# A change to a kernel

A Trainium2 kernel in raw Bass. Each change is traced through the code before it is run; then its result is given, and at the end why.

## The inputs

From the reference program:

~~~python
kernel_name = 'mk_xattn_ffn_d4_seqx_r8_df6a52'
~~~

The reference program's inputs, by name, type and shape:

~~~text
x: float32 [8, 56, 256]
ctx_2048: float32 [8, 1500, 256]
itok_BxS_0_1023: int32 [8, 56]
mask_BxS2_bk0: bool [8, 1500]
mask_BxS2_ff1: float32 [8, 1500]
L0_xattn_W_kvc: float32 [256, 64]
L0_xattn_W_dq: float32 [256, 96]
L0_xattn_W_uq: float32 [96, 2048]
L0_xattn_W_qr: float32 [96, 1024]
L0_xattn_W_uk: float32 [64, 2048]
L0_xattn_W_kr: float32 [64, 64]
L0_xattn_W_uv: float32 [64, 2048]
L0_xattn_W_o: float32 [2048, 256]
L0_ffn_W1: float32 [1024, 256]
L0_ffn_W2: float32 [256, 1024]
L1_ffn_gate_w: float32 [16, 256]
L1_ffn_expert_gate_up: float32 [16, 352, 256]
L1_ffn_expert_down: float32 [16, 256, 176]
L1_ffn_shared_gate_up: float32 [1408, 256]
L1_ffn_shared_down: float32 [256, 704]
L1_ffn_shared_gate_vec: float32 [1, 256]
L2_xattn_Wq: float32 [256, 256]
L2_xattn_bq: float32 [256]
L2_xattn_Wk: float32 [256, 256]
L2_xattn_bk: float32 [256]
L2_xattn_Wv: float32 [256, 256]
L2_xattn_bv: float32 [256]
L2_xattn_Wqf: float32 [64, 16]
L2_xattn_Wkf: float32 [64, 16]
L2_xattn_Wo: float32 [256, 256]
L2_xattn_bo: float32 [256]
L2_ffn_w_gate: float32 [704, 256]
L2_ffn_w_up: float32 [704, 256]
L2_ffn_w_down: float32 [256, 704]
L2_ffn_up_reorder_index: int32 [256]
L2_ffn_down_reorder_index: int32 [704]
L3_xattn_Wq: float32 [256, 2048]
L3_xattn_Wk: float32 [256, 2048]
L3_xattn_Wv: float32 [256, 2048]
L3_xattn_Wo: float32 [2048, 256]
L3_ffn_gate_w: float32 [256, 8]
L3_ffn_w_gate_up: float32 [8, 256, 1024]
L3_ffn_w_down: float32 [8, 512, 256]
L3_ffn_shared_gate_up: float32 [256, 1024]
L3_ffn_shared_down: float32 [512, 256]
~~~

## The kernel

This version passes the check below. Parts that the changes do not touch are left out, as marked.

~~~python
from contextlib import ExitStack
import numpy as np
import concourse.bass as bass
from concourse import mybir
F32 = mybir.dt.float32
BF16 = mybir.dt.bfloat16
I32 = mybir.dt.int32
U32 = mybir.dt.uint32
U8 = mybir.dt.uint8
ACT = mybir.ActivationFunctionType
ALU = mybir.AluOpType
AXIS = mybir.AxisListType
REDUCE = bass.bass_isa.ReduceOp
P = 128
B, S, D = 8, 56, 256
SP = 64
PAIRS = B // 2
T = B * SP
TOK = B * S
DC = D // P
# ... lines 21 to 52 left out
class Core:
# ... lines 54 to 60 left out
        self.ident = sb("ident", [P, P])
# ... lines 62 to 69 left out
        self.psum = ctx.enter_context(nc.psum_tensor("psum", [P, 8, 512], F32))
        self.stage_sems = []
        self.const_ready = self.sem("const_ready")
        self.dve_step = self.sem("dve_step")
# ... lines 74 to 119 left out
    def first_context_hi(self, act):
        act.sem_inc(self.t_hi_ready, AHEAD)
        act.wait_ge(self.memory_t_in[0], DMA)
        for c in range(DC):
            act.copy(self.t_parts[0][:, c, :], self.ctx_t[:, 0, c, :]).then_inc(self.t_hi_ready, 1)
        act.wait_ge(self.memory_w_in, 5 * DMA)
        for full, hi, _lo in self.memory_w_splits():
            act.copy(hi, full).then_inc(self.memory_w_hi, 1)
# ... lines 128 to 150 left out
    def new_norm(self, turned=True):
# ... lines 152 to 158 left out
    def row_stats(self, dve, link, a):
# ... lines 160 to 165 left out
        dve.tensor_scalar(self.var_eps[:, 2 * a:2 * a + 2], self.mean_var[:, 2 * a:2 * a + 2, 1], EPS, None,
                          ALU.add).then_inc(self.ln_stats, 1)
# ... lines 168 to 178 left out
    def keep_busy(self, pe, n, bank=5):
        for _ in range(n):
            pe.matmul(self.psum[:, bank, :], self.idle[:, 0:P], self.idle[:, :], start=True, stop=True)
# ... lines 182 to 218 left out
H, HD = 16, 128
KVC, QC, R = 64, 96, 64
WIN = 9
GQ = 14
GROUPS = S // GQ
GR = GQ * WIN
HH = H // 2
ROW0 = GQ * HH
def window_attention(core):
    nc, dram, ps = core.nc, core.dram, core.psum
    k_ln = core.new_norm()
    dve0, Z = core.dve_n, AHEAD
    scale = 1.0 / float(np.sqrt(np.float32(HD + R)))
    ctx = ExitStack()
    with ctx:
# ... lines 234 to 245 left out
        w_o = sb("w_o", [P, H, D])
# ... lines 247 to 270 left out
        vals = sb("vals", [GR, 2, GROUPS, KVC])
# ... lines 272 to 277 left out
        lat = sb("lat", [P, HH, T])
# ... lines 279 to 311 left out
        lat_ready = sem("w_lat_ready")
        out_mm = sem("w_out_mm")
# ... lines 314 to 320 left out
        def _(sp):
            sp.dma_start(core.ident[:, :], dram["c_ident"]).then_inc(core.const_ready, DMA)
# ... lines 323 to 332 left out
            for dst, src in ((w_uv_t, "w_uv_t"), (w_o, "w_o")):
                sp.dma_start(dst[:, :, :], dram[src]).then_inc(out_in, DMA)
        @block.gpsimd
        def _(pool):
# ... lines 337 to 349 left out
            pool.wait_ge(q_rot, 2 * HH)
            pool.wait_ge(q_abs, 1 + 2 * HH)
# ... lines 352 to 359 left out
        def _(pe):
# ... lines 361 to 384 left out
            for j in range(HH):
# ... lines 386 to 388 left out
                bank = 3 * (j % 2)
                pe.matmul(packed(ps[:, bank, 0:TOK]), w_abs[:, j * P:(j + 1) * P], lq, start=True, stop=True)
                for k in range(2):
                    ins = pe.matmul(packed(ps[:, bank + 1 + k, 0:TOK]), w_qr[:, k, j * P:(j + 1) * P], lq,
                                    start=True, stop=True)
                ins.then_inc(q_mm, 1)
            def value_output(a):
                if a:
                    pe.wait_ge(comp_ready, 4)
                for j in range(4 * a, 4 * a + 4):
                    for k in range(2):
                        ins = pe.matmul(ps[k * KVC:(k + 1) * KVC, 6 + j // 2 % 2, (j % 2) * D:(j % 2 + 1) * D],
                                        w_uv_t[:, j + k * HH, :], w_o[:, j + k * HH, :], start=True, stop=True)
                ins.then_inc(comp_mm, 1)
            def turn_rows(b):
# ... lines 404 to 408 left out
                for c, done in ((2, 0), (0, 1), (1, 2)):
                    if done and b >= 3:
                        pe.wait_ge(prob_t_ready, Z + 2 * (b - 3) + done)
                    for g in range(GROUPS):
                        ins = pe.transpose(ps[:, c, g * GR:(g + 1) * GR], got[:, b % 2, g, c * P:(c + 1) * P],
                                           core.ident[0:GR, 0:GR])
# ... lines 415 to 426 left out
            def turn_keys(b):
                if b >= B:
                    return
                for g in range(GROUPS):
                    ins = pe.transpose(ps[0:GR, 2, g * P:(g + 1) * P], keys[:, b % 2, g * GR:(g + 1) * GR],
                                       core.ident[:, :])
                ins.then_inc(val_mm, 1)
            def score(b):
# ... lines 435 to 439 left out
                for k in range(2):
                    for g in range(GROUPS):
                        ins = pe.matmul(ps[0:ROW0, 5 + k, g * GR:(g + 1) * GR],
                                        q_now[:, b % 2, g, k * HH:(k + 1) * HH, :].rearrange("p h q -> p (h q)"),
                                        keys[:, b % 2, g * GR:(g + 1) * GR], start=True, stop=True)
                ins.then_inc(score_mm, 1)
            def turn_probs(b):
                pe.wait_ge(normed, Z + b + 1)
                for k in range(2):
                    for g in range(GROUPS):
                        ins = pe.transpose(ps[0:GR, k, g * ROW0:(g + 1) * ROW0], prob[:, k, g * GR:(g + 1) * GR],
                                           core.ident[0:ROW0, 0:ROW0])
                    ins.then_inc(prob_turned, 1)
            def mix(b):
                pe.wait_ge(val_ready, Z + b + 1)
                pe.wait_ge(lat_ready, Z + b)
                pe.wait_ge(prob_t_ready, Z + 2 * b + 2)
                for g in range(GROUPS):
                    at = slice(g * ROW0, (g + 1) * ROW0)
                    for k in range(2):
# ... lines 460 to 471 stand in the diff
            pe.wait_ge(q_rot, 2 * HH)
            pe.wait_ge(q_abs, 1 + 2 * HH)
            turn_rows(0)
# ... lines 475 to 480 left out
            turn_keys(0)
            turn_rows(2)
            for b in range(B):
# ... lines 484 to 495 stand in the diff
        def _(act):
            load_rows(act, 0)
            for dst, src in ((w_uq_t, "w_uq_t"), (w_uk_t, "w_uk_t")):
# ... lines 499 to 503 left out
            act.copy(w_abs[:, :], ps[0:QC, 3:5, :].rearrange("p a n -> p (a n)")).then_inc(comp_ready, 1)
            act.wait_ge(q_mm, 1)
            act.copy(q_lat[:, :], ps[0:QC, 7, :]).then_inc(q_abs, 1)
            act.wait_ge(comp_mm, 2)
            act.copy(w_key[:, :, KVC:P], ps[:, 6, 0:2 * P].rearrange("p (c k) -> p c k", c=2)[:, :, 0:R]) \
                .then_inc(comp_ready, 1)
            act.copy(w_key_sw[:, :, :], ps[:, 6, 0:2 * P].rearrange("p (c k) -> p c k", c=2)[:, :, R:P]) \
                .then_inc(comp_ready, 1)
            for j in range(HH):
                act.wait_ge(q_mm, 2 + j)
                for k in range(2):
                    act.copy(q_cat[0:KVC, :, 2 * j + k, :],
                             ps[k * KVC:(k + 1) * KVC, 3 * (j % 2), 0:TOK]
                             .rearrange("p (n q) -> p n q", q=GQ)).then_inc(q_abs, 1)
            def value_output(a):
                act.wait_ge(comp_mm, 3 + a)
                act.copy(w_vo[:, 4 * a:4 * a + 4, :].rearrange("p j n -> p (j n)"),
                         ps[:, 6:8, :].rearrange("p a n -> p (a n)")).then_inc(comp_ready, 1)
            def turned_rows(b):
# ... lines 523 to 526 left out
                for c in range(2):
                    act.copy(got_t[:, c, :], ps[:, c, 0:gt]).then_inc(got_t_ready, 1)
            def latent_keys(b):
# ... lines 530 to 533 left out
                act.copy(keys[0:KVC, b % 2, :], ps[0:KVC, 3, 0:gt]).then_inc(key_latent, 1)
            def values(b):
# ... lines 536 to 539 left out
                act.copy(vals[:, b % 2, :, :],
# ... lines 541 to 551 left out
            def turned_probs(b):
                for k in range(2):
                    act.wait_ge(prob_turned, Z + 2 * b + k + 1)
                    act.wait_ge(lat_mm, Z + b)
                    act.copy(prob_t[:, k, :], ps[0:GR, k, 0:GROUPS * ROW0]).then_inc(prob_t_ready, 1)
# ... lines 557 to 571 left out
        def _(dve):
            link = InOrder(dve, core.dve_step, dve0)
            for x in (key_ready, score_sb, maxed, normed, lat_ready):
# ... lines 575 to 585 left out
            link(dve.tensor_scalar(row_f[:, :], seg_k[:, :], win_k[:, 0:1], 0.0, ALU.add, ALU.max))
            link(dve.tensor_scalar(row_c[:, :], row_f[:, :], float(LK - 1), None, ALU.min))
            dve.tensor_tensor(rows_at[:, :], row_c[:, :], seq_row[:, :], ALU.add).then_inc(rows_known, 1)
            n_g = B * GROUPS
            link(dve.tensor_tensor(kid[:, :, :], seg_r[:, :].unsqueeze(2).to_broadcast([ROW0, n_g, WIN]),
                                   win_r[:, :].unsqueeze(1).to_broadcast([ROW0, n_g, WIN]), ALU.add))
# ... lines 592 to 594 left out
            link(dve.tensor_tensor(mask[:, :, :].rearrange("p n (q w) -> p n q w", w=WIN),
                                   diag[:, :].rearrange("p (q w) -> p q w", w=WIN).unsqueeze(1)
                                   .to_broadcast([ROW0, n_g, GQ, WIN]),
                                   outside[:, :, :].unsqueeze(2).to_broadcast([ROW0, n_g, GQ, WIN]), ALU.add))
            dve.wait_ge(query_in, DMA * 2)
            for j in range(HH):
                bank = 3 * (j % 2)
                dve.wait_ge(q_mm, 2 + j)
                link(dve.tensor_tensor(packed(rope_a[:, :]), packed(ps[:, bank + 1, 0:TOK]),
                                       rope_q[:, 0:1, :].to_broadcast([P, B, S]), ALU.mult))
                link(dve.tensor_tensor(packed(rope_b[:, :]), packed(ps[:, bank + 2, 0:TOK]),
                                       rope_q[:, 1:2, :].to_broadcast([P, B, S]), ALU.mult))
                for k in range(2):
                    r = slice(k * R, (k + 1) * R)
                    dve.tensor_tensor(q_cat[KVC:P, :, 2 * j + k, :],
                                      rope_a[r, :].rearrange("p (n q) -> p n q", q=GQ),
                                      rope_b[r, :].rearrange("p (n q) -> p n q", q=GQ), ALU.add) \
# ... lines 612 to 619 left out
            def rotary_keys(b):
# ... lines 621 to 628 left out
                dve.tensor_tensor(keys[KVC:P, b % 2, :], keys[KVC:P, b % 2, :], key_sin[KVC:P, :], ALU.add) \
                    .then_inc(key_ready, 1)
            def scored(b):
# ... lines 632 to 636 left out
                dve.scalar_tensor_tensor(scores[:, b % 2, :, :], ps[0:ROW0, 5:7, 0:gt], scale,
                                         mask[:, b * GROUPS:(b + 1) * GROUPS, :].rearrange("p g r -> p (g r)")
                                         .unsqueeze(1).to_broadcast([ROW0, 2, gt]),
                                         ALU.mult, ALU.add).then_inc(score_sb, 1)
# ... lines 641 to 650 left out
            def mixed(b):
                dve.wait_ge(lat_mm, Z + b + 1)
                dst = lat[:, :, b * SP:b * SP + S].rearrange("p j (g q) -> p g j q", g=GROUPS)
                dve.tensor_copy(dst, ps[:, 7, 0:GROUPS * ROW0].rearrange("p (g j q) -> p g j q", g=GROUPS, q=GQ)) \
                    .then_inc(lat_ready, 1)
# ... lines 656 to 667 left out
            for a in range(2):
                dve.wait_ge(out_mm, a + 1)
                link(dve.tensor_tensor(core.x_rows[:, 2 * a:2 * a + 2, :].rearrange("p i d -> p (i d)"),
                                       core.x_rows[:, 2 * a:2 * a + 2, :].rearrange("p i d -> p (i d)"),
                                       ps[:, 3 + a, :], ALU.add))
# ... lines 673 to 675 left out
        core.freed = (out_mm, 2)
FF0 = 1024
FT0 = FF0 // P
# ... lines 679 to 681 left out
def lookup_ffn(core):
    nc, dram, ps = core.nc, core.dram, core.psum
# ... lines 684 to 686 left out
    with ctx:
# ... lines 688 to 690 left out
        w2 = sb("f_w2", [P, FT0, D])
        tenths = sb("f_tenths", [P, 2, TOK])
        act_t = sb("f_act_t", [P, FT0, T])
        sem = core.sem
        w1_in, w2_in, up_mm, rounded, acted, out_mm = (sem("f_" + n) for n in
                                               ("w1_in", "w2_in", "up_mm", "rounded", "acted", "out_mm"))
# ... lines 697 to 707 left out
        def _(pe):
# ... lines 709 to 711 left out
            for f in range(FT0):
                if f >= 4:
                    pe.wait_ge(rounded, f - 3)
                for c in range(DC):
# ... lines 716 to 725 stand in the diff
                if i % 2:
                    ins.then_inc(out_mm, 1)
        @block.scalar
        def _(act):
            core.ln_scalar(act, k_ln)
            for f in range(FT0):
                act.wait_ge(rounded, f + 1)
                act.activation(unpad(act_t[:, f, :]), packed(tenths[:, f % 2, :]), ACT.Gelu_apprx_tanh,
                               scale=STEP).then_inc(acted, 1)
            core.first_context_hi(act)
        @block.vector
        def _(dve):
            link = InOrder(dve, core.dve_step, dve0)
            link(dve.memset(act_t[:, :, :], 0.0))
            for f in range(FT0):
                dve.wait_ge(up_mm, f + 1)
                if f >= 2:
                    dve.wait_ge(acted, f - 1)
                t = tenths[:, f % 2, :]
                link(dve.tensor_scalar(t, ps[:, 2 + f % 4, 0:TOK], 1.0 / STEP, QMIN, ALU.mult, ALU.max))
                link(dve.tensor_scalar(t, t, QMAX, ROUND, ALU.min, ALU.add))
                dve.tensor_scalar(t, t, ROUND, None, ALU.subtract).then_inc(rounded, 1)
            core.first_context_lo(dve)
            for a in range(2):
                dve.wait_ge(out_mm, a + 1)
                rows = core.x_rows[:, 2 * a:2 * a + 2, :].rearrange("p i d -> p (i d)")
                link(dve.tensor_tensor(rows, rows, ps[:, (7, 0)[a], :], ALU.add))
# ... lines 753 to 755 left out
        core.freed = (out_mm, 2)
NH2, HD2, FD2 = 16, 16, 64
HP = NH2 // 2
# ... lines 759 to 764 left out
FG = 512
# ... lines 766 to 770 left out
def memory_attention_and_features(core):
    nc, dram, ps = core.nc, core.dram, core.psum
    k_ln = core.new_norm()
    dve0, pool0, Z = core.dve_n, core.pool_n, AHEAD
    fp8 = core.fp8_weights
    ctx = ExitStack()
    with ctx:
# ... lines 778 to 802 left out
        v_now = sb("v_now", [KP, 2, 2, HP, VW])
# ... lines 804 to 806 left out
        names = ("r_in", "mask_in", "scored", "q_staged",
                 "score_mm", "maxed", "mask_read", "exped", "turned", "turned_sb", "out_mm", "added",
                 "kt_mm", "k_hi_ready", "k_lo_ready", "v_mm", "v_sb",
                 "feat_mm", "feat_act", "key_summed", "sum_mm", "sum_sb", "sum_turned", "sum_kept")
        (r_in, mask_in, scored, q_staged,
         score_mm, maxed, mask_read, exped, turned, turned_sb, out_mm, added,
# ... lines 813 to 822 left out
        def _(sp):
# ... lines 824 to 830 left out
            with sp.Fori(1, PAIRS) as n:
# ... lines 832 to 840 left out
                sp.wait_ge(out_mm, Z + n)
# ... lines 842 to 858 left out
        def _(pe):
            for s in (score_mm, turned, out_mm, kt_mm, v_mm, feat_mm, sum_mm, sum_turned):
# ... lines 861 to 877 left out
            def turn_probs(n):
                pe.wait_ge(exped, Z + n + 1)
                pe.wait_ge(feat_act, Z + 2 * KT * (2 * n + 1) - 4)
                for u in range(3):
                    if u == 2:
                        pe.wait_ge(turned_sb, Z + 3 * n + 1)
                    for x in range(4):
                        t = 4 * u + x
                        ins = pe.transpose(ps[0:KP, u % 2, x * P:(x + 1) * P], prob[:, t * KP:(t + 1) * KP],
                                           core.ident[:, :])
                    ins.then_inc(turned, 1)
            def mix(n):
                pe.wait_ge(turned_sb, Z + 3 * n + 3)
# ... lines 891 to 895 left out
                ins.then_inc(out_mm, 1)
# ... lines 897 to 996 left out
        def _(act):
            for s in (exped, turned_sb, k_hi_ready, v_sb, feat_act, sum_sb):
                act.sem_inc(s, Z)
            def split_context(b, n, k):
                act.wait_ge(v_mm, Z + ROUNDS * b)
                act.wait_ge(t_in[k], DMA * (n + 1))
                for c in range(DC):
                    act.copy(t_hi[:, c, :], ctx_t[:, k, c, :]).then_inc(t_hi_ready, 1)
# ... lines 1005 to 1013 left out
            def rounds(b):
                for u in range(ROUNDS):
# ... lines 1016 to 1023 left out
                    for x in range(2):
                        act.wait_ge(feat_mm, Z + KT * b + 2 * u + x + 1)
                        for h in range(2):
                            act.activation(feat[:, u % 2, x, h, :], ps[0:KP, bank_of(u, 2 * x + h), :], ACT.Relu) \
# ... lines 1028 to 1030 left out
            def turned_probs(n):
                for u in range(3):
                    act.wait_ge(turned, Z + 3 * n + u + 1)
                    act.copy(prob_t[:, 4 * u:4 * u + 4, :].rearrange("p t q -> p (t q)"),
                             ps[0:KP, u % 2, :]).then_inc(turned_sb, 1)
            def keep_sums(b):
                act.wait_ge(sum_mm, Z + (ROUNDS + 1) * (b + 1))
                act.wait_ge(sum_turned, Z + b)
                act.copy(sums_sb[:, :], ps[:, 7, :]).then_inc(sum_sb, 1)
# ... lines 1040 to 1052 left out
        def _(dve):
# ... lines 1054 to 1061 left out
            def mask_scores(n):
# ... lines 1063 to 1069 left out
                dve.wait_ge(turned, Z + 3 * n)
                dve.scalar_tensor_tensor(prob[:, :].rearrange("p (m n) -> p m n", m=3), ps[:, 0:3, 0:KN],
                                         1.0 / 16.0, mask_add.rearrange("p (m n) -> p m n", m=3),
                                         ALU.mult, ALU.add).then_inc(scored, 1)
# ... lines 1074 to 1076 left out
            def add_out(n):
# ... lines 1078 to 1080 left out
                dve.wait_ge(out_mm, Z + n + 1)
                row = core.x_rows[:, n, :]
                dve.scalar_tensor_tensor(row, ps[:, 2, 0:D], inv[:, 0:1], row,
                                         ALU.mult, ALU.add).then_inc(added, 1)
# ... lines 1085 to 1112 left out
            def sequence(b, each_tile=None):
                dve.wait_ge(key_summed, Z + KT * b)
                link(dve.tensor_copy(mask_now[:, :], mask2[:, b, :]))
                for e in range(6):
                    dve.wait_ge(k_hi_ready, Z + 6 * b + e + 1)
                    at = slice((e % 3) * KN, (e % 3 + 1) * KN)
                    dve.scalar_tensor_tensor(k_lo[:, e // 3, at], ps[:, 4 + e % 3, 0:KN],
                                             b_k[:, e // 3:e // 3 + 1], k_hi[:, e // 3, at].bitcast(F32),
                                             ALU.add, ALU.subtract).then_inc(k_lo_ready, 1)
# ... lines 1122 to 1125 left out
                for u in range(ROUNDS):
# ... lines 1127 to 1132 left out
                    for x in range(2):
# ... lines 1134 to 1139 left out
                        else:
                            dve.wait_ge(key_summed, Z + KT * b + t + x)
                            dve.scalar_tensor_tensor(feat_sum[:, :, :], feat[:, u % 2, x, :, :],
                                                     mask_now[:, t + x:t + x + 1], feat_sum[:, :, :],
                                                     ALU.mult, ALU.add).then_inc(key_summed, 1)
# ... lines 1145 to 1154 left out
                elif n + 1 < PAIRS:
                    mask_scores(n + 1)
            for a in range(2):
                core.norm_rows(dve, k_ln + 1, a)
# ... lines 1159 to 1164 stand in the diff
    dve0 = core.dve_n
    ctx = ExitStack()
    with ctx:
        def sb(name, shape, dt=F32):
            return ctx.enter_context(nc.sbuf_tensor("l_" + name, shape, dt))
        w_q = sb("w_q", [P, DC, D])
        w_o = sb("w_o", [P, DC, D])
        w_qf = sb("w_qf", [P, FG])
# ... lines 1173 to 1175 left out
        q_t = sb("q_t", [P, 2, T])
        feat_t = sb("feat_t", [P, HP, T])
        den = sb("den", [P, PAIRS, NH2])
        vals = sb("vals", [P, PAIRS, D])
        bias = sb("bias", [P, PAIRS, D])
        vals_t = sb("vals_t", [P, DC, T])
        sem = core.sem
        wq_in, w_in, q_mm, q_sb, feat_mm, feat_even, feat_odd, att_mm, divided, turned, turned_sb, out_mm = (sem("l_" + n) for n in (
            "wq_in", "weights_in", "q_mm", "q_sb", "feat_mm", "feat_even", "feat_odd", "att_mm", "divided", "turned", "turned_sb",
            "out_mm"))
        loads = ((w_qf[:, :], "l_w_qf"), (w_o[:, :, :], "l_w_o"))
# ... lines 1187 to 1198 left out
        @block.gpsimd
        def _(pool):
            core.ln_pool(pool, k_ln)
# ... lines 1202 to 1208 stand in the diff
            for g in range(2):
                for c in range(DC):
                    ins = pe.matmul(ps[:, 2 + g, :], w_q[:, c, g * P:(g + 1) * P], core.xn_cols[:, c, :],
                                    start=(c == 0), stop=(c == DC - 1))
                ins.then_inc(q_mm, 1)
            pe.wait_ge(w_in, n_in)
            for p in range(HP):
# ... lines 1216 to 1247 stand in the diff
            core.ln_scalar(act, k_ln)
            act.wait_ge(wq_in, 2 * DMA)
            for g in range(2):
                act.wait_ge(q_mm, g + 1)
                act.activation(q_t[:, g, :], ps[:, 2 + g, :], ACT.Identity, bias=b_q[:, g:g + 1]) \
# ... lines 1253 to 1262 stand in the diff
            link = InOrder(dve, core.dve_step, dve0)
# ... lines 1264 to 1270 stand in the diff
                row = vals[:, i, :].rearrange("p (h e) -> p h e", e=HD2)
                bias_row = bias[:, i, :].rearrange("p (h e) -> p h e", e=HD2)
                each = den[:, i, :].rearrange("p (h k) -> p h k", k=2)
                link(dve.tensor_copy(each, got[:, :, 2 * HD2:BW]))
                link(dve.tensor_tensor(bias_row, b_v[:, :].rearrange("p (h e) -> p h e", e=HD2),
                                       den[:, i, :].unsqueeze(2).to_broadcast([P, NH2, HD2]), ALU.mult))
                link(dve.tensor_tensor(vals[:, i, :].rearrange("p (h e) -> p h e", h=HP),
                                       bias[:, i, :].rearrange("p (h e) -> p h e", h=HP),
                                       got[:, :, 0:2 * HD2], ALU.add))
                link(dve.tensor_scalar(den[:, i, :], den[:, i, :], 1e-8, None, ALU.add))
                link(dve.reciprocal(den[:, i, :], den[:, i, :]))
                dve.tensor_tensor(row, row, den[:, i, :].unsqueeze(2).to_broadcast([P, NH2, HD2]),
                                  ALU.mult).then_inc(divided, 1)
            for i in range(PAIRS):
                link(dve.tensor_tensor(core.x_rows[:, i, :], core.x_rows[:, i, :], b_o[:, :], ALU.add))
            for a in range(2):
                dve.wait_ge(out_mm, a + 1)
                rows = core.x_rows[:, 2 * a:2 * a + 2, :].rearrange("p i d -> p (i d)")
                link(dve.tensor_tensor(rows, rows, ps[:, a, :], ALU.add))
                core.row_stats(dve, link, a)
                if a:
                    dve.wait_ge(core.ln_rows, PAIRS * (k_ln + 1) + 2)
                    link(dve.tensor_reduce(core.row_peak[:, 0:2], core.xn_rows[:, 0:2, :], AXIS.X, ALU.max,
                                           apply_absolute_value=True))
                core.norm_rows(dve, k_ln + 1, a)
            core.dve_n = link.n
        core.freed = (out_mm, 2)
# ... lines 1298 to 1308 left out
class Fp8Weights:
    def __init__(self, core, ctx):
        def sb(name, shape, dt=F32):
            return ctx.enter_context(core.nc.sbuf_tensor("q_" + name, shape, dt))
        self.core = core
        self.order = sb("order", [P, FT2], I32)
        self.rows = sb("w_rows", [P, 2, FT2, D])
# ... lines 1316 to 1322 left out
        core = self.core
        sp.dma_start(self.order[:, :], core.dram["q_order"]).then_inc(core.fp8_order_in, DMA)
        sp.dma_start(self.down[:, :, :], core.dram["q_w_down"]).then_inc(core.fp8_down_in, DMA)
    def gather(self, pool):
        core = self.core
        pool.wait_ge(core.fp8_order_in, DMA)
        for k, src in enumerate(("q_w_gate", "q_w_up")):
            for f in range(FT2):
                pool.indirect_dma_start(self.rows[:, k, f, :], None, core.dram[src],
                                        bass.IndirectOffsetOnAxis(ap=self.order[:, f:f + 1], axis=0)) \
                    .then_inc(core.fp8_rows_in, DMA)
    def tile(self, n):
        if n < 2 * FT2:
            return self.rows[:, n // FT2, n % FT2, :], self.rows_hi[:, n // FT2, n % FT2, :]
# ... lines 1337 to 1347 left out
    def round(self, pool, link, n):
        core = self.core
# ... lines 1350 to 1353 left out
        link(pool.tensor_tensor(w, w, unit, ALU.add))
# ... lines 1355 to 1358 left out
def quantised_ffn(core):
    nc, dram, ps = core.nc, core.dram, core.psum
    k_ln = core.new_norm(turned=False)
    dve0, pool0 = core.dve_n, core.pool_n
    ctx = ExitStack()
    with ctx:
# ... lines 1365 to 1367 left out
        w_parts = (fp8.rows_hi[:, :, :, :].bitcast(F32), fp8.rows[:, :, :, :])
# ... lines 1369 to 1390 left out
        (w_turned, w_cols_ready, peak_known, peak_all, x_quant, x_turned,
         x_cols_ready, up_mm, silued, hid_ready, peak2_known, peak2_all, hid_quant,
         scales_known, scaled_once, hid_scaled, hid_turned, hid_cols_ready,
         out_mm, row_scales) = (sem("q_" + n) for n in (
            "w_turned", "w_cols_ready", "peak_known", "peak_all",
            "x_quant", "x_turned", "x_cols_ready", "up_mm", "silued", "hid_ready", "peak2_known", "peak2_all",
            "hid_quant", "scales_known", "scaled_once", "hid_scaled", "hid_turned", "hid_cols_ready", "out_mm", "row_scales"))
# ... lines 1398 to 1405 left out
        def _(pe):
            def peaks_by_row(bank, known, turned):
                pe.wait_ge(known, 1)
                pe.transpose(ps[:, bank, 0:P], spread[:, :], core.ident[:, :]).then_inc(turned, 1)
            n = 0
            pe.wait_ge(core.fp8_rounded, FP8_TILES)
            for k in range(2):
                for f in range(FT2):
                    if n >= 6:
                        pe.wait_ge(w_cols_ready, n - 5)
                    for m, part in enumerate(w_parts):
                        for c in range(DC):
                            ins = pe.transpose(ps[:, 2 + n % 6, m * D + c * P:m * D + (c + 1) * P],
                                               part[:, k, f, c * P:(c + 1) * P], core.ident[:, :])
                    ins.then_inc(w_turned, 1)
                    n += 1
            for f in range(FT2):
# ... lines 1423 to 1426 left out
                for m, part in enumerate(wd_parts):
                    for c in range(DC):
                        ins = pe.transpose(ps[0:w, 2 + n % 6, m * D + c * P:m * D + (c + 1) * P],
# ... lines 1430 to 1436 stand in the diff
                    for c in range(DC):
                        ins = pe.transpose(ps[:, h, (2 * c + i % 2) * P:(2 * c + i % 2 + 1) * P],
                                           xq[:, i, c * P:(c + 1) * P], core.ident[:, :])
# ... lines 1440 to 1442 left out
            for i in range(PAIRS):
# ... lines 1444 to 1453 left out
                                                xq_cols[:, c, i * P:(i + 1) * P],
                                                w_cols[:, m, k, c, a * half:(a + 1) * half],
                                                start=(c == 0 and m == 0), stop=(c == DC - 1 and m == 1))
# ... lines 1457 to 1463 stand in the diff
                    pe.wait_ge(hid_cols_ready, 2 * (i - 1))
                for f in range(FT2):
                    w = min(P, FF2 - f * P)
                    ins = pe.transpose(ps[0:w, 2 * (i % 2) + f // 4, (f % 4) * P:(f % 4 + 1) * P],
                                       hid[:, i, f * P:f * P + w], core.ident[:, :])
                ins.then_inc(hid_turned, 1)
            turn_hid(0)
            for i in range(PAIRS):
# ... lines 1472 to 1474 left out
                for f in range(FT2):
                    w = min(P, FF2 - f * P)
                    for m in range(2):
                        ins = pe.matmul(ps[:, 6 + i // 2, (i % 2) * D:(i % 2 + 1) * D], hid_cols[0:w, i % 2, f, :],
                                        wd_cols[0:w, m, f, :], start=(f == 0 and m == 0),
# ... lines 1480 to 1486 stand in the diff
            for k in range(2):
                for f in range(FT2):
                    act.wait_ge(w_turned, n + 1)
                    act.copy(w_cols[:, :, k, :, f * P:(f + 1) * P],
# ... lines 1491 to 1493 left out
            for f in range(FT2):
                w = min(P, FF2 - f * P)
                act.wait_ge(w_turned, n + 1)
                act.copy(wd_cols[0:w, :, f, :], ps[0:w, 2 + n % 6, :].rearrange("p (m d) -> p m d", m=2)) \
                    .then_inc(w_cols_ready, 1)
                n += 1
            for h in range(2):
                act.wait_ge(x_turned, h + 1)
                act.copy(xq_cols[:, :, 2 * h * P:(2 * h + 2) * P],
# ... lines 1503 to 1518 left out
            for i in range(PAIRS):
# ... lines 1520 to 1523 left out
                act.copy(hid_cols[:, i % 2, 0:4, :].rearrange("p f n -> p (f n)"), ps[:, b, :]) \
                    .then_inc(hid_cols_ready, 1)
                act.copy(hid_cols[:, i % 2, 4, :], ps[:, b + 1, 0:P]).then_inc(core.act_step, 1)
                act.copy(hid_cols[0:FF2 % P, i % 2, 5, :], ps[0:FF2 % P, b + 1, P:2 * P]) \
                    .then_inc(hid_cols_ready, 1)
        @block.vector
        def _(dve):
# ... lines 1531 to 1535 left out
            def global_scale(rows_peak, g, known, turned, bank):
                link(dve.tensor_reduce(g[:, 0:1], rows_peak[:, :], AXIS.X, ALU.max))
                dve.tensor_copy(spread[:, :], g[:, 0:1].to_broadcast([P, P])).then_inc(known, 1)
                dve.wait_ge(turned, 1)
                link(dve.tensor_reduce(g[:, 1:2], ps[:, bank, 0:P], AXIS.X, ALU.max))
# ... lines 1541 to 1547 left out
            for h in range(2):
                rows = slice(2 * h, 2 * h + 2)
# ... lines 1550 to 1553 left out
                exponents(xq[:, rows, :], x_unit[:, rows, :])
                link(dve.tensor_tensor(xq[:, rows, :], xq[:, rows, :], x_unit[:, rows, :], ALU.add))
# ... lines 1556 to 1573 left out
            for i in range(PAIRS):
# ... lines 1575 to 1580 left out
                link(dve.tensor_tensor(hid[:, i, :], hid[:, i, :], unit[:, :], ALU.add))
# ... lines 1582 to 1584 left out
            for i in range(PAIRS):
                dve.wait_ge(out_mm, i // 2 + 1)
                row = core.x_rows[:, i, :]
                ins = dve.scalar_tensor_tensor(row, ps[:, 6 + i // 2, (i % 2) * D:(i % 2 + 1) * D],
                                               hid_scale[:, i:i + 1], row, ALU.mult, ALU.add)
# ... lines 1590 to 1594 left out
        core.freed = (out_mm, 2)
RT = H * S // P
WS = 4
def full_attention(core):
    nc, dram, ps = core.nc, core.dram, core.psum
    k_ln = core.new_norm()
    dve0, Z = core.dve_n, AHEAD
    ctx = ExitStack()
    with ctx:
# ... lines 1604 to 1634 left out
        names = ("first_in", "raw_in", "t_hi_ready", "t_lo_ready", "r_hi_ready", "r_lo_ready", "head_mm",
                 "x_lo_ready", "w_hi_ready", "w_lo_ready", "head_hi_ready", "head_lo_ready",
                 "fold_mm", "fold_sb", "q_staged", "q_hi_ready", "q_lo_ready", "score_mm", "maxed", "exped", "turned",
                 "p_hi_ready", "p_lo_ready", "mix_mm", "mix_sb", "mix_turned", "mix_kept", "v_mm", "v_hi_ready", "v_lo_ready", "mixed_hi_ready", "mixed_lo_ready",
                 "out_mm", "half_mm",
                 "cleared")
        (first_in, raw_in, t_hi_ready, t_lo_ready, r_hi_ready, r_lo_ready, head_mm,
         x_lo_ready, w_hi_ready, w_lo_ready, head_hi_ready, head_lo_ready,
         fold_mm, fold_sb, q_staged, q_hi_ready, q_lo_ready, score_mm, maxed, exped, turned,
         p_hi_ready, p_lo_ready, mix_mm, mix_sb, mix_turned, mix_kept, v_mm, v_hi_ready, v_lo_ready, mixed_hi_ready, mixed_lo_ready,
         out_mm, half_mm,
# ... lines 1646 to 1705 left out
            with pool.Fori(1, PAIRS) as i:
                for x in range(2 * RT):
                    stage(i, x)
        @block.tensor
# ... lines 1710 to 1718 stand in the diff
                pe.wait_ge(head_lo_ready, Z + n - 1)
                for c in range(DC):
                    for m, (wt, x) in enumerate(split(w_parts, x_parts)):
                        ins = pe.matmul(packed(ps[:, 2 + s % 2, 0:TOK]), wt[:, s, c * P:(c + 1) * P],
# ... lines 1723 to 1756 left out
            def turn_mixed(n, x):
                pe.wait_ge(mix_sb, Z + n + 1)
                for c in range(DC):
                    ins = pe.transpose(ps[:, 6 + x % 2, D + c * P:D + (c + 1) * P],
                                       mixed[:, x % 2, c * P:(c + 1) * P], core.ident[:, :])
# ... lines 1762 to 1773 left out
            def turn_probs(n, x):
                pe.wait_ge(exped, Z + n + 1)
                for u in range(3):
                    for y in range(4):
                        t = 4 * u + y
                        ins = pe.transpose(ps[0:KP, 3 * (x % 2) + u, y * P:(y + 1) * P],
                                           prob[:, x % 2, t * KP:(t + 1) * KP], core.ident[:, :])
                    ins.then_inc(turned, 1)
# ... lines 1782 to 1822 left out
            def output(n, s):
                pe.wait_ge(v_lo_ready, Z + n + 1)
                pe.wait_ge(w_lo_ready, Z + H + n + 1)
                for t in range(PAIRS):
                    for v, wt in split(head_parts, w_parts):
                        ins = pe.matmul(ps[:, t // 2, (t % 2) * D:(t % 2 + 1) * D],
                                        v[:, s % 2, t * P:(t + 1) * P], wt[:, s, D:2 * D],
                                        start=False, stop=False, skip_group_check=True)
                    if t == 1:
                        ins.then_inc(half_mm, 1)
                ins.then_inc(out_mm, 1)
            for n in range(H):
                value(n, n % WS)
# ... lines 1836 to 1842 stand in the diff
                      mix_kept):
                act.sem_inc(x, Z - 2 if x is t_hi_ready else Z)
            def split_turned(b, s, c):
                act.wait_ge(raw_in, DMA * 2 * b)
                act.wait_ge(score_mm, Z + RT * (b - 1))
                act.copy(t_hi[:, s, c, :], raw_t[:, c, :]).then_inc(t_hi_ready, 1)
            def split_quarter(k):
                act.wait_ge(first_in, DMA * WS)
                part = slice(k % 2 * LK // 2, (k % 2 + 1) * LK // 2)
                act.copy(t_hi[:, 0, k // 2, part], raw_t[:, k // 2, part]).then_inc(t_hi_ready, 1)
            def split_rows(b, u):
                act.wait_ge(raw_in, DMA * (2 * b + 1))
                act.wait_ge(mix_mm, Z + 3 * (RT * b - 1) + u + 1)
                act.copy(r_hi[:, 4 * u:4 * u + 4, :], raw_r[:, 4 * u:4 * u + 4, :]).then_inc(r_hi_ready, 1)
            def split_weights(n, i, s):
                act.wait_ge(w_in[s], DMA * (i + 1))
                act.wait_ge(fold_mm, Z + n - WS + 1)
                act.copy(w_hi[:, s, :], w[:, s, :]).then_inc(w_hi_ready, 1)
            split_weights(0, 0, 0)
            core.ln_scalar(act, k_ln, x_hi)
            def queries(n, s):
                act.wait_ge(head_mm, Z + n + 1)
                act.wait_ge(fold_mm, Z + n - 1)
                act.copy(head_hi[:, s % 2, 0:TOK], ps[:, 2 + s % 2, 0:TOK]).then_inc(head_hi_ready, 1)
            def split_queries(n, x):
                act.wait_ge(q_staged, Z + n + 1)
                act.wait_ge(score_mm, Z + n - 1)
                act.copy(q_hi[:, x % 2, :, :], q_tile[:, x % 2, :, :]).then_inc(q_hi_ready, 1)
# ... lines 1871 to 1886 left out
            def exp(n, x):
                act.wait_ge(maxed, Z + n + 1)
                act.wait_ge(turned, Z + 3 * (n - 1))
# ... lines 1890 to 1893 left out
            def keep_mixed(i, x, n):
                act.wait_ge(mix_turned, Z + n + 1)
                act.copy(query_tile(i, x), ps[:, 6 + x % 2, D:2 * D].rearrange("p (c n) -> p c n", c=DC)) \
                    .then_inc(mix_kept, 1)
            def attention(i, first=False, last=False):
                for x in range(2 * RT):
                    n = i * 2 * RT + x
                    b, r = x // RT, x % RT
                    for u in range(3):
                        act.wait_ge(turned, Z + 3 * n + u + 1)
                        act.wait_ge(mix_mm, Z + 3 * n + u - 2)
                        act.copy(p_hi[:, 4 * u:4 * u + 4, :].rearrange("p t n -> p (t n)"),
# ... lines 1906 to 1928 left out
            def split_outputs(n):
                s = n % WS
                act.wait_ge(w_in[s], DMA * (turns + n // WS + 1))
                act.wait_ge(out_mm, Z + n - WS + 1)
                act.copy(w_hi[:, s, :], w[:, s, :]).then_inc(w_hi_ready, 1)
                act.wait_ge(mix_kept, Z + B * RT)
                act.wait_ge(v_mm, Z + n - 1)
                act.copy(mixed_hi[:, s % 2, :, :].rearrange("p c (b q) -> p c b q", b=B),
# ... lines 1937 to 1939 left out
            for n in range(H):
                act.wait_ge(v_mm, Z + n + 1)
                act.wait_ge(out_mm, Z + n - 1)
                act.copy(unpad(head_hi[:, n % 2, :]), packed(ps[:, 2 + n % 2, 0:TOK])).then_inc(v_hi_ready, 1)
# ... lines 1944 to 1946 left out
        def _(dve):
# ... lines 1948 to 2077 left out
            for a, done in enumerate((half_mm, out_mm)):
                dve.wait_ge(done, (Z if a else 0) + H)
                rows = core.x_rows[:, 2 * a:2 * a + 2, :].rearrange("p i d -> p (i d)")
                link(dve.tensor_tensor(rows, rows, ps[:, a, :], ALU.add))
# ... lines 2082 to 2085 left out
        core.freed = (out_mm, Z + H)
# ... lines 2087 to 2089 left out
def moe(core, tag, experts, top_k, tiles, shared_gate, per_owner, more_stages):
    nc, dram, ps = core.nc, core.dram, core.psum
# ... lines 2092 to 2094 left out
    nl = experts + int(shared_gate)
    ctx = ExitStack()
    with ctx:
# ... lines 2098 to 2101 left out
        before = sb("before", [P, experts, experts])
# ... lines 2103 to 2150 left out
        def _(pool):
            core.ln_pool(pool, k_ln)
            if shared_gate:
# ... lines 2154 to 2159 left out
        def _(pe):
# ... lines 2161 to 2195 left out
            def turn_out():
                for c in range(DC):
                    pe.wait_ge(cols_sb, c + 1)
                    for t in range(PAIRS):
                        ins = pe.transpose(ps[:, 2 + t // 2, t % 2 * D + c * P:t % 2 * D + (c + 1) * P],
                                           out_cols[:, c, t * P:(t + 1) * P], core.ident[:, :])
# ... lines 2202 to 2208 left out
            for t in range(PAIRS):
                ins = pe.transpose(ps[0:ne, 7, t * P:(t + 1) * P], combine[:, t, :], core.ident[:, :])
# ... lines 2211 to 2218 left out
            with hinted_loop(pe, 1, turns) as i:
                for s in range(SLOTS):
                    n = i * SLOTS + s
                    up(n, s)
                    if s % per_owner == 0:
                        owner(n, s)
# ... lines 2225 to 2232 stand in the diff
            for c in range(DC):
                act.wait_ge(core.ln_cols, core.cols_ready(k_ln))
                act.copy(x_hi[:, c, :], core.xn_cols[:, c, :]).then_inc(x_hi_ready, 1)
            def split_weights(n, i, s):
# ... lines 2237 to 2239 left out
                act.copy(w_hi[:, s, :], w[:, s, :]).then_inc(w_hi_ready, 1)
# ... lines 2241 to 2245 left out
            if shared_gate:
# ... lines 2247 to 2252 left out
            def hidden(n, s, first=False):
# ... lines 2254 to 2256 left out
                act.copy(hid_hi[:, s % 2, :], hid[:, s % 2, :]).then_inc(hid_hi_ready, 1)
# ... lines 2258 to 2262 left out
            act.copy(comb[0:ne, :], ps[0:ne, 7, :]).then_inc(comb_hi_ready, 1)
# ... lines 2264 to 2281 left out
            act.copy(unpad(out_cols[:, 0, :]), packed(ps[:, 0, 0:TOK])).then_inc(cols_sb, 1)
        @block.vector
        def _(dve):
# ... lines 2285 to 2315 left out
            link(dve.tensor_reduce(rank[:, :, :], g4, AXIS.X, ALU.add))
# ... lines 2317 to 2319 left out
            link(dve.tensor_reduce(total[:, :], prob[:, :, :], AXIS.X, ALU.add))
            link(dve.reciprocal(total[:, :], total[:, :]))
            if shared_gate:
                dve.wait_ge(exped, 2)
                link(dve.tensor_scalar(sig[:, :], sig[:, :], 1.0, None, ALU.add))
# ... lines 2325 to 2358 left out
            for a in range(2):
                dve.wait_ge(out_turned, a + 1)
                rows = core.x_rows[:, 2 * a:2 * a + 2, :].rearrange("p i d -> p (i d)")
                link(dve.tensor_tensor(rows, rows, ps[:, 2 + a, :], ALU.add))
# ... lines 2363 to 2368 left out
        core.freed = (out_turned, 2)
# ... lines 2370 to 2373 left out
def moe_1(core):
    moe(core, "m1_", E1, K1, TILES1, shared_gate=True, per_owner=1, more_stages=True)
def moe_3(core):
    moe(core, "m3_", E3, K3, TILES3, shared_gate=False, per_owner=SLOTS, more_stages=False)
# ... lines 2378 to 2386 left out
def layouts(a):
# ... lines 2388 to 2390 left out
    out["seg_r"] = np.tile(seg.transpose(2, 0, 1).reshape(GQ, B * GROUPS), (HH, 1))
# ... lines 2392 to 2395 left out
    own = np.tile(np.arange(GQ), HH)[:, None] == np.repeat(np.arange(GQ), WIN)[None, :]
# ... lines 2397 to 2475 left out
        core = Core(nc, ctx, dram)
# ... lines 2477 to 2505 left out
~~~

## The check

Each version is built for the chip and then run in the instruction-level simulator with its race detector on. The run must end, and the outputs must be finite and agree with the reference within bounds. A version can fail by a data race, a semaphore race, a deadlock, NaN or inf, wrong values, a read of memory that it has not written, or a refusal by the build. The simulator fills memory that was never written with NaN and refuses most reads of bytes that still belong to an earlier tile.

## Change 1, to the kernel above

~~~diff
--- before.py
+++ after.py
@@ -460,12 +460,13 @@
                         ins = pe.matmul(ps[k * KVC:(k + 1) * KVC, 7, at], vals[:, b % 2, g, :], prob_t[:, k, at],
                                         start=True, stop=True)
                 ins.then_inc(lat_mm, 1)
-            def output(i):
-                pe.wait_ge(lat_ready, Z + 2 * i + 2)
-                for j in range(HH):
+            def output(i, heads=range(HH)):
+                if heads[0] == 0:
+                    pe.wait_ge(lat_ready, Z + 2 * i + 2)
+                for j in heads:
                     ins = pe.matmul(ps[:, 3 + i // 2, (i % 2) * D:(i % 2 + 1) * D], lat[:, j, i * P:(i + 1) * P],
                                     w_vo[:, j, :], start=(j == 0), stop=(j == HH - 1))
-                if i % 2:
+                if i % 2 and heads[-1] == HH - 1:
                     ins.then_inc(out_mm, 1)
             pe.wait_ge(out_in, DMA * 2)
             value_output(0)
@@ -484,12 +485,15 @@
                 score(b + 1)
                 project(b + 2)
                 turn_keys(b + 1)
-                if b >= B - 2:
-                    output(b - (B - 2))
+                if b == B - 2:
+                    output(0, range(HH - 4))
                 if b == B - 1:
-                    output(2)
+                    output(1)
+                    output(2, range(HH - 4))
                 turn_probs(b)
                 turn_rows(b + 3)
+                if b >= B - 2:
+                    output((0, 2)[b - (B - 2)], range(HH - 4, HH))
                 mix(b)
             output(3)
         @block.scalar
@@ -716,10 +720,11 @@
                     ins = pe.matmul(packed(ps[:, 2 + f % 4, 0:TOK]), w1[:, c, f * P:(f + 1) * P], core.tok(c),
                                     start=(c == 0), stop=(c == DC - 1))
                 ins.then_inc(up_mm, 1)
-            pe.wait_ge(acted, FT0)
             pe.wait_ge(w2_in, DMA)
             for i in range(PAIRS):
                 for f in range(FT0):
+                    if i == 0:
+                        pe.wait_ge(acted, f + 1)
                     ins = pe.matmul(ps[:, (7, 0)[i // 2], (i % 2) * D:(i % 2 + 1) * D],
                                     act_t[:, f, i * P:(i + 1) * P], w2[:, f, :],
                                     start=(f == 0), stop=(f == FT0 - 1))
@@ -1159,6 +1164,7 @@
             keep_kv(B - 1)
             core.dve_n = link.n
         core.freed = (sum_turned, Z + B)
+FEAT_BANK = (0, 4, 5, 6, 7, 1, 2, 3)
 def linear_attention(core):
     nc, dram, ps = core.nc, core.dram, core.psum
     k_ln = core.new_norm()
@@ -1202,7 +1208,6 @@
         @block.tensor
         def _(pe):
             pe.wait_ge(core.retired, 1)
-            core.keep_busy(pe, 11)
             core.ln_tensor(pe, k_ln)
             pe.wait_ge(core.ln_cols, core.cols_ready(k_ln))
             pe.wait_ge(wq_in, 2 * DMA)
@@ -1216,32 +1221,31 @@
                 if p % 4 == 0:
                     pe.wait_ge(q_sb, p // 4 + 1)
                 r = slice((p % 4) * QUAD, (p % 4 + 1) * QUAD)
-                pe.matmul(ps[:, (4 + p) % 8, :], w_qf[r, (p % 4) * P:(p % 4 + 1) * P], q_t[r, p // 4, :],
+                pe.matmul(ps[:, FEAT_BANK[p], :], w_qf[r, (p % 4) * P:(p % 4 + 1) * P], q_t[r, p // 4, :],
                           start=True, stop=True).then_inc(feat_mm, 1)
-            pe.wait_ge(feat_even, HP // 2)
-            pe.wait_ge(feat_odd, HP // 2)
             for b in range(B):
                 for p in range(HP):
+                    if b == 0:
+                        pe.wait_ge(feat_odd if p % 2 else feat_even, p // 2 + 1)
                     ins = pe.matmul(ps[(b % 2) * SP:(b % 2 + 1) * SP, b // 2, p * BW:(p + 1) * BW],
                                     feat_t[:, p, b * SP:(b + 1) * SP], core.kv_sums[:, b, p, :],
                                     start=True, stop=True)
                 if b % 2:
                     ins.then_inc(att_mm, 1)
-            for i in range(PAIRS):
-                pe.wait_ge(divided, i + 1)
-                for c in range(DC):
-                    ins = pe.transpose(ps[:, 4 + c, i * P:(i + 1) * P], vals[:, i, c * P:(c + 1) * P],
-                                       core.ident[:, :])
-            ins.then_inc(turned, 1)
-            pe.wait_ge(turned_sb, DC)
-            for i in range(PAIRS):
-                for c in range(DC):
-                    ins = pe.matmul(ps[:, i // 2, (i % 2) * D:(i % 2 + 1) * D],
-                                    vals_t[:, c, i * P:(i + 1) * P], w_o[:, c, :],
-                                    start=(c == 0), stop=(c == DC - 1))
-                if i % 2:
-                    ins.then_inc(out_mm, 1)
-            core.keep_busy(pe, 8)
+            for a in range(2):
+                for i in (2 * a, 2 * a + 1):
+                    pe.wait_ge(divided, i + 1)
+                    for c in range(DC):
+                        ins = pe.transpose(ps[:, 4 + a, (2 * c + i % 2) * P:(2 * c + i % 2 + 1) * P],
+                                           vals[:, i, c * P:(c + 1) * P], core.ident[:, :])
+                ins.then_inc(turned, 1)
+                pe.wait_ge(turned_sb, a + 1)
+                for i in (2 * a, 2 * a + 1):
+                    for c in range(DC):
+                        ins = pe.matmul(ps[:, a, (i % 2) * D:(i % 2 + 1) * D],
+                                        vals_t[:, c, i * P:(i + 1) * P], w_o[:, c, :],
+                                        start=(c == 0), stop=(c == DC - 1))
+                ins.then_inc(out_mm, 1)
         @block.scalar
         def _(act):
             act.wait_ge(core.retired, 1)
@@ -1253,10 +1257,11 @@
                     .then_inc(q_sb, 1)
             for p in range(0, HP, 2):
                 act.wait_ge(feat_mm, p + 1)
-                act.activation(feat_t[:, p, :], ps[:, (4 + p) % 8, :], ACT.Relu).then_inc(feat_even, 1)
-            act.wait_ge(turned, 1)
-            for c in range(DC):
-                act.copy(vals_t[:, c, :], ps[:, 4 + c, :]).then_inc(turned_sb, 1)
+                act.activation(feat_t[:, p, :], ps[:, FEAT_BANK[p], :], ACT.Relu).then_inc(feat_even, 1)
+            for a in range(2):
+                act.wait_ge(turned, a + 1)
+                act.copy(vals_t[:, :, 2 * a * P:(2 * a + 2) * P],
+                         ps[:, 4 + a, :].rearrange("p (c n) -> p c n", c=DC)).then_inc(turned_sb, 1)
         @block.vector
         def _(dve):
             dve.wait_ge(core.retired, 1)
@@ -1264,7 +1269,7 @@
             dve.wait_ge(w_in, n_in)
             for p in range(1, HP, 2):
                 dve.wait_ge(feat_mm, p + 1)
-                dve.tensor_scalar(feat_t[:, p, :], ps[:, (4 + p) % 8, :], 0.0, None, ALU.max).then_inc(feat_odd, 1)
+                dve.tensor_scalar(feat_t[:, p, :], ps[:, FEAT_BANK[p], :], 0.0, None, ALU.max).then_inc(feat_odd, 1)
             for i in range(PAIRS):
                 dve.wait_ge(att_mm, i + 1)
                 got = ps[:, i, 0:HP * BW].rearrange("p (h w) -> p h w", w=BW)
@@ -1430,7 +1435,6 @@
                                            part[:, c, f * P:f * P + w], core.ident[:, :])
                 ins.then_inc(w_turned, 1)
                 n += 1
-            core.keep_busy(pe, 2, bank=0)
             def turn_x(h):
                 for i in (2 * h, 2 * h + 1):
                     pe.wait_ge(x_quant, i + 1)
@@ -1457,7 +1461,6 @@
                 ins.then_inc(up_mm, 1)
             pe.wait_ge(hid_ready, PAIRS)
             peaks_by_row(2, peak2_known, peak2_all)
-            core.keep_busy(pe, 22)
             def turn_hid(i):
                 pe.wait_ge(hid_quant, i + 1)
                 if i >= 2:
@@ -1480,7 +1483,6 @@
                                         stop=(f == FT2 - 1 and m == 1))
                 if i % 2:
                     ins.then_inc(out_mm, 1)
-            core.keep_busy(pe, 8)
         @block.scalar
         def _(act):
             n = 0
@@ -1710,9 +1712,7 @@
         def _(pe):
             for x in (head_mm, fold_mm, score_mm, turned, mix_mm, mix_turned, v_mm, out_mm):
                 pe.sem_inc(x, Z)
-            core.keep_busy(pe, 12)
             core.ln_tensor(pe, k_ln)
-            core.keep_busy(pe, 10)
             pe.wait_ge(x_lo_ready, Z + 2)
             def head(n, s):
                 pe.wait_ge(w_lo_ready, Z + n + 1)
@@ -1836,7 +1836,6 @@
                 if n:
                     output(n - 1, (n - 1) % WS)
             output(H - 1, WS - 1)
-            core.keep_busy(pe, 14)
         @block.scalar
         def _(act):
             for x in (w_hi_ready, head_hi_ready, v_hi_ready, exped, q_hi_ready, t_hi_ready, r_hi_ready, p_hi_ready,
@@ -2225,8 +2224,6 @@
                     down(n - 1, (s - 1) % SLOTS)
             down(tiles - 1, SLOTS - 1, last=True)
             turn_out()
-            if shared_gate:
-                core.keep_busy(pe, 8)
         @block.scalar
         def _(act):
             core.ln_scalar(act, k_ln)
~~~

### Trace

1. Hunks in order.
- Window attention `output(i, heads)`: banks 3 and 4, `lat`, `w_vo`, `lat_ready`, `out_mm`.
- Window attention loop: output 0 and output 2 are each issued in two halves around `turn_probs` and `turn_rows`.
- `lookup_ffn`: the `acted` wait moves into the `i == 0` loop; bank 7, `act_t`.
- `FEAT_BANK` replaces `(4 + p) % 8` in PE, ScalarE and VectorE; banks 0 to 7.
- Linear attention: `feat_even`/`feat_odd` waits go per `p` at `b == 0`. The tail is split by `a`; banks 4, 5, 0, 1; `turned`, `turned_sb`, `out_mm`.
- `keep_busy` is removed at nine places; bank 5 (once bank 0), reads `idle`.

2. Window halves, by hand. HH = 8, B = 8. At b = 6, `output(0, range(4))` has `heads[0]` = 0, waits `lat_ready` Z+2 and issues j = 0..3 into bank 3 columns 0:256, with start only at j = 0. Then `turn_probs(6)` writes banks 0 and 1, and `turn_rows(9)` is called. Then `output((0, 2)[0], range(4, 8))` issues j = 4..7 with stop at 7. At b = 7 the order is output(1) in full, output(2) heads 0..3, turns, output(2) heads 4..7, mix(7), output(3).

3. Does anything clear the written bits of an open group? The Trainium skill's PSUM page says a start matmul clears the whole 2 KiB bank on its quadrants. Between the halves of output(0), the visible writes go to banks 0 and 1; the visible destinations of `turn_rows` are banks 2, 0 and 1. Output(1) starts in bank 3 only after j = 7 of output(0). Output(2) sits alone in bank 4 until output(3), which follows its last half. The sums survive.

4. Counts of `out_mm`. The condition `i % 2 and heads[-1] == HH - 1` holds for output(1) and output(3), whose default range ends at 7, giving 2. VectorE waits `a + 1`, so 1 and 2. At value 1 both groups of bank 3 are complete, since PE matmuls complete in program order.

5. Are the second halves missing a wait on `lat`? Columns i*128:(i+1)*128 were covered by the first half's wait on the same queue. `mixed(6)` writes columns 384:440, while output(0) reads 0:128 and output(2) reads 256:384. Output(0)'s first half sits at the old position, so its ordering against the old readers of bank 3 is as strong as before; output(2) also starts at the same place. `turn_probs` waits on `normed`, which no output feeds, so no cycle appears.

6. `lookup_ffn`. For i = 0, f = 0 the wait is `acted` 1, and the matmul reads `act_t[:, 0, 0:128]`. The 56 real columns per sequence come from ScalarE. The pads come from `link(dve.memset(act_t...))`, which is linked ahead of the VectorE operation that raises `rounded`, which ScalarE waits on before `acted`. The pads are therefore ordered too. At f = 7 the wait is 8, so i = 1..3 need none.

7. Does bank 7 meet a concurrent engine there? VectorE reads `2 + f % 4`, that is banks 2..5, and ScalarE reads `tenths` in SBUF. No access overlaps bank 7. i = 2 writes bank 0 after all waits. VectorE's rounding never depends on these matmuls, since all up matmuls are already issued. This closes.

8. Feature banks: p = 0..7 go to 0, 4, 5, 6, 7, 1, 2, 3, a permutation used identically by the writer and both readers. Banks 2 and 3 held the queries; they are overwritten at p = 6 and 7, after `q_sb` 2 was waited at p = 4. Bank 0 is now written after `q_sb` 1 instead of 2. Does that lose an order against an earlier phase? `q_sb` comes from ScalarE in this phase, and its two activations differ only in g. The `retired` and `ln_cols` waits stand ahead of both, so what is ordered against VectorE's earlier work is unchanged.

9. Attention at b = 0. p = 0 waits `feat_even` 1, meaning ScalarE has read bank 0 and written `feat_t[:, 0]`. Only then does PE write bank 0. p = 1 waits `feat_odd` 1, p = 2 `feat_even` 2, and so on to p = 7 with `feat_odd` 4. Meanwhile the readers touch banks 5, 7, 2 and 4, 6, 1, 3, never bank 0. b = 2 writes bank 1, whose reader (p = 5) was waited as `feat_odd` 3. b = 4 and 6 write banks 2 and 3, also covered.

10. `core.kv_sums` was formerly read only after `feat_odd` 4, a VectorE event later than `keep_kv(B - 1)`. Is the first read, `kv_sums[:, 0, 0, :]`, now unordered? It belongs to sequence 0. Visible code puts only `keep_kv(B - 1)` after `norm_rows`; PE has waited `ln_cols`, which depends on those `norm_rows`. Sequence 7 is read at b = 7, after `feat_odd` 4 as before. The body of `keep_kv` is left out. On the printed lines the first read is ordered.

11. Tail of linear attention, a = 0. PE waits `divided` 1 and 2 and transposes into bank 4 at columns (2c + i%2)*128: i = 0 at 0 and 256, i = 1 at 128 and 384. ScalarE copies `ps[:, 4, :]` seen as c by 256 into `vals_t[:, :, 0:256]`. Column c*256 + (i%2)*128 lands at `vals_t[:, c, i*128]`, which the matmul reads. For a = 1 the bank is 5 and the columns 256:512. Both operands have shape [128, 2, 256].

12. Bank 0 is overwritten by the output matmuls while VectorE still runs i = 2 and 3. Is a read of bank 0 pending? The reads of `got` for i = 0 precede `divided` 1 through `link`. Bank 1 is written at a = 1, after `divided` 4. VectorE is then on SBUF work. After `out_mm` 1 it reads bank 0 while PE writes banks 5 and 1. Bank 4 was last read for p = 1 and bank 5 for p = 2, both waited.

13. Counts and cycles. `turned` reaches 2, `turned_sb` 2, `out_mm` 2, matching the waits `a + 1` and `core.freed = (out_mm, 2)`. VectorE finishes all four `divided` before it waits on `out_mm`, so PE can always reach a = 1.

14. Removed `keep_busy` calls. The function holds no wait and no increment. Did a reader rely on its bytes? It wrote full bank 5 or bank 0 junk. In `quantised_ffn`, the visible copies read only transposed extents: `ps[0:w, ...]`, and `FF2 % P` partitions for tile 5. In `full_attention` the output uses `start=False` on banks 0 and 1; bank 5 junk does not touch those bits. The `cleared` lines are left out, but the removed calls in that phase never wrote banks 0 or 1.

15. Next-phase overlap after the shorter linear tail: the weight transposes of `quantised_ffn` write banks 2..7. Bank 5's ScalarE read is covered by `turned_sb` 2, and VectorE's reads of 2 and 3 by `divided` 4, both waited by PE. No gap opens.

16. Weighing. No fault is found. The riskiest new access is the b = 0, p = 0 attention matmul into bank 0 with its early read of `kv_sums`, closed by `pe.wait_ge(feat_odd if p % 2 else feat_even, p // 2 + 1)` together with the earlier `ln_cols` wait. The remaining doubt is the unseen body of `keep_kv`. The forecast is a pass.

Verdict before the run: it passes the check (chance of passing: 91 in 100).

### Result

The version passed the check.

## Why change 1 passed

A near version failed with a data race:

~~~text
PsumBankConflict: PSUM bank conflict (core 0): PE WRITE(psum) and the earlier DVE READ(psum) both use PSUM bank 6, partitions 0-31, and nothing orders them: the earlier instruction is DVE instruction #662 and engine PE is only synchronized with DVE instructions through #657.
Prior Instruction I-7583 : DVE TensorTensor wait:S[l_out_mm]>=1 out=[dt.float32@x_rows_set:[[1024, 128], [1, 512]]] in=[dt.float32@x_rows_set:[[1024, 128], [1, 512]], dt.float32@psum_set+3072:[[4096, 128], [1, 512]]] op=AluOpType.add  update:S[dve_step]++1
[cut]
~~~

From that version to this one:

~~~diff
--- before.py
+++ after.py
@@ -1243,5 +1243,5 @@
                 for i in (2 * a, 2 * a + 1):
                     for c in range(DC):
-                        ins = pe.matmul(ps[:, 6 + a, (i % 2) * D:(i % 2 + 1) * D],
+                        ins = pe.matmul(ps[:, a, (i % 2) * D:(i % 2 + 1) * D],
                                         vals_t[:, c, i * P:(i + 1) * P], w_o[:, c, :],
                                         start=(c == 0), stop=(c == DC - 1))
@@ -1292,5 +1292,5 @@
                 dve.wait_ge(out_mm, a + 1)
                 rows = core.x_rows[:, 2 * a:2 * a + 2, :].rearrange("p i d -> p (i d)")
-                link(dve.tensor_tensor(rows, rows, ps[:, 6 + a, :], ALU.add))
+                link(dve.tensor_tensor(rows, rows, ps[:, a, :], ALU.add))
                 core.row_stats(dve, link, a)
                 if a:
~~~

The risky place is the tail of linear attention, where VectorE reads the output sums after PE has finished its last block there. In the passing version PE writes `ps[:, a, (i % 2) * D:(i % 2 + 1) * D]` and VectorE adds `ps[:, a, :]`, so these late reads use banks 0 and 1.

The near version wrote and read `6 + a`. The message names the VectorE add waiting for `l_out_mm` >= 1. Its PSUM offset, 3072 = 6 × 512, is bank 6, and PE was ordered only through VectorE #657, short of #662.

The PE writer is not named. It is likely a weight transpose of `quantised_ffn`, into `ps[:, 2 + n % 6, ...]`: n = 4 is bank 6. Those transposes wait on `fp8_rounded`, and on `w_cols_ready` only from n = 6, so no printed wait covers the VectorE add.

Banks 0 and 1 lie outside 2..7. `turn_x` reuses bank 0 as `ps[:, h, ...]` only after `x_quant`, which belongs to quantising the rows the add feeds; bank 1 is reused first by `peaks_by_row`, behind its wait on `peak_known`. The printed code and message decide the near case. The Trainium skill's PSUM page also calls two engines on one bank and quadrant at once a collision.

On a chip. No chip run of this version is shown, and a pass in the simulator leaves that open.

The trace in hindsight. The forecast was right. Step 13 settled the counts and step 12 the reuse of banks 0 and 1 inside the phase. Step 15 reached the boundary that the near run broke and named the next phase's banks 2..7. It checked VectorE's reads of 2 and 3, but never set the final adds in banks 0 and 1 against that range, so the deciding comparison is missing. Step 10 rested on the left-out body of `keep_kv` and the left-out norm code; the pass settles its doubt about `kv_sums` for the simulator. Step 14 left the `cleared` lines open, and the pass found no fault there.

To carry over. When a phase's last PSUM output is rewritten or given a bank, compare the bank of its final VectorE read with the first banks the next phase's PE writes, and find a wait that covers that read.
